# A change to a kernel

A Trainium2 kernel in raw Bass. Each change is traced through the code before it is run; then its result is given, and at the end why.

## The kernel

This version passes the check below. Parts that the changes do not touch are left out, as marked.

~~~python
from contextlib import ExitStack
import concourse.bass as bass
from concourse import mybir
F32 = mybir.dt.float32
BF16 = mybir.dt.bfloat16
I32 = mybir.dt.int32
ALU = mybir.AluOpType
ACT = mybir.ActivationFunctionType
AX = mybir.AxisListType
P = 128
B, S, H = 8, 512, 256
NH, HD = 16, 16
T = B * S
NT = T // P
QT = S // P
HC = H // P
# ... lines 17 to 30 left out
RB = 8
NS, RANK, TAPS = 16, 64, 4
BCR = 2 * NS
# ... lines 34 to 46 left out
def rows(v, n):
    return v.rearrange("(a n) -> a n", a=1).to_broadcast([P, n])
def build_attention(nc, sems, x, cf, cb, d, eps, way, rest, x_rest):
# ... lines 50 to 56 left out
    with ExitStack() as ctx:
        def sb(name, shape, dt=F32):
            return ctx.enter_context(nc.sbuf_tensor(name, shape, dt))
        def ps(name, shape):
            return ctx.enter_context(nc.psum_tensor(name, shape, F32))
        used = []
        def sem(name):
            used.append(sems.enter_context(nc.semaphore(name)))
            return used[-1]
# ... lines 66 to 75 left out
        xT = sb("at_xT", [P, HC, S])
        qk32 = sb("qk32", [P, 4, S])
        parts = sb("parts", [P, SPLITS, 4, S], BF16)
        KS = [sb(f"KS{i}", [MROWS, NH, S], BF16) for i in range(2)]
        QS = [sb(f"QS{i}", [MROWS, NH, S], BF16) for i in range(2)]
        V = [sb(f"V{i}", [P, QT, NH, HG]) for i in range(2)]
        rowmax = sb("rowmax", [P, QT, NH])
        m32 = sb("m32", [NH, S])
        mparts = sb("mparts", [NH, SPLITS, S], BF16)
        probs = [sb(f"probs{i}", [P, PTW]) for i in range(2)]
        recip = sb("recip", [P, 2, QT, 4])
        oT = sb("oT", [P, S])
        attn = sb("attn", [P, QT, H])
        attnT = sb("attnT", [P, HC, S])
        scr = nc.dram_tensor("qk_parts", [2, SPLITS, 4, P, S], BF16).ap()
# ... lines 91 to 134 left out
        def schedule(eng, norm, project, values, maxima, attend):
            for b in range(2):
                norm(b)
                project(b, b)
                values(b, b)
            maxima(0, 0)
            attend(0, 0, True, True)
            with eng.Fori(0, (B - 4) // 2) as it:
                for par in range(2):
                    attend(2 * it + 1 + par, 1 - par, True, True)
            attend(B - 3, 1, True, True)
            attend(B - 2, 0, True, False)
            attend(B - 1, 1, False, False)
# ... lines 148 to 159 left out
        def _(sp):
# ... lines 161 to 167 left out
            def store_parts(b, par):
                split, read = b + 1, 16 * 12 * (b - 1)
                sp.compute_val(read)
                sp.wait_ge(qk_part3, split)
# ... lines 172 to 201 left out
            schedule(sp, norm, project, values, maxima, attend)
        @block.gpsimd
        def _(pool):
# ... lines 205 to 221 left out
            schedule(pool, norm, project, values, maxima, attend)
            way.scatter(pool, B - 1, (B - 1) % 2)
        @block.scalar
        def _(act):
# ... lines 226 to 230 left out
            def turned(b):
                for c in range(HC):
                    act.wait_ge(xT_psum, HC * b + c + 1)
                    nc.scalar.copy(xT[:, c, :], misc[1 - c][:, :]).then_inc(xT_ready, 1)
# ... lines 235 to 253 left out
            def second_part(b):
                act.wait_ge(m_rest1, b + 1)
                nc.scalar.copy(mparts[:, 1, :], m32[:, :]).then_inc(m_part2, 1)
# ... lines 257 to 259 left out
            def group_out(b, g):
# ... lines 261 to 263 left out
                nc.scalar.copy(oT[:, :], O[:, :]).then_inc(oT_evac, 1)
            def attend(b, par, nxt, more):
                for h in range(NH):
                    if h >= 2:
                        act.wait_ge(pv_done, NH * b + h - 1)
                    elif not isinstance(b, int) or b >= 1:
# ... lines 270 to 294 left out
                for c in range(HC):
                    act.wait_ge(aT_psum, HC * b + c + 1)
                    nc.scalar.copy(attnT[:, c, :], misc[1 - c][:, :]).then_inc(aT_evac, 1)
            nc.scalar.preload_act_table_set(LN_EXP)
            act.wait_ge(w_in, 16 * NW)
            schedule(act, norm, project, values, maxima, attend)
# ... lines 301 to 303 left out
        def _(dve):
# ... lines 305 to 315 left out
            def normalize(b):
# ... lines 317 to 319 left out
                for i in range(QT):
                    last = nc.vector.tensor_scalar(xh[:, i, :], x[:, QT * b + i, :], mv[:, i, 0:1], rstd[:, i:i + 1],
                                                   ALU.subtract, ALU.mult)
                last.then_inc(xh_ready, 1)
            def values(b, par):
                if not isinstance(b, int) or b >= 2:
                    dve.wait_ge(pv_done, NH * (b - 1))
                for n in range(2):
                    dve.wait_ge(v_psum, 2 * b + n + 1)
                    nc.vector.tensor_tensor(
                        V[par][:, 2 * n:2 * n + 2, :, 0:HD],
                        misc[1 - n][:, :].rearrange("p (i h e) -> p i h e", i=2, h=NH),
                        vbias[:, :].rearrange("p (a h e) -> p a h e", a=1, h=NH).to_broadcast([P, 2, NH, HD]),
                        ALU.add).then_inc(v_evac, 1)
# ... lines 334 to 338 left out
            def split(b, step):
# ... lines 340 to 342 left out
                elif step == 1:
# ... lines 344 to 351 left out
            def project(b, par):
                for step in range(3):
                    split(b, step)
# ... lines 355 to 357 left out
            def group(b, g):
# ... lines 359 to 365 left out
                nc.vector.tensor_tensor(a, o[:, :, :, 0:HD],
                                        recip[:, g % 2].rearrange("p i (h a) -> p i h a", a=1).to_broadcast([P, QT, 4, HD]),
                                        ALU.mult).then_inc(o_read, 1)
            def attend(b, par, nxt, more):
                for h in range(NH):
# ... lines 371 to 377 left out
                    if more and h in SPLIT_SLOTS:
                        split(b + 2, SPLIT_SLOTS.index(h))
# ... lines 380 to 391 left out
                for n in range(2):
# ... lines 393 to 395 left out
                    nc.vector.tensor_tensor(xb, xb, pair, ALU.add).then_inc(wo_evac, 1)
                    dve.wait_ge(wo_evac, 2 * b + n + 1)
                    nc.vector.tensor_tensor(
                        xb, xb, obias[:, :].rearrange("p (a e) -> p a e", a=1).to_broadcast([P, 2, H]),
                        ALU.add).then_inc(wo_sum, 1)
# ... lines 401 to 409 left out
            schedule(dve, norm, project, values, maxima, attend)
# ... lines 411 to 416 left out
        def _(pe):
# ... lines 418 to 479 left out
            def scores(b, par, h, ahead):
                for n, kts in enumerate(((0,), (1,), (2, 3))):
# ... lines 482 to 486 left out
                    for kt in kts:
                        w = S - kt * P
                        nc.tensor.matmul(sc[n][:, at:at + w], KS[par][:, h, kt * P:(kt + 1) * P], QS[par][:, h, kt * P:S],
# ... lines 490 to 493 left out
            def weigh(b, par, h, ahead):
# ... lines 495 to 498 left out
                for kt in range(QT):
                    if kt == 1:
                        ahead(1)
                    last = nc.tensor.matmul(O[r, kt * P:S], V[par][:, kt, h, :], probs[h % 2][:, KOFF[kt]:KOFF[kt] + S - kt * P],
                                            start=kt == 0, stop=kt == QT - 1, skip_group_check=True)
                last.then_inc(pv_done, 1)
            def turn_heads(b, g, more):
# ... lines 506 to 511 left out
                elif g >= 2:
# ... lines 513 to 518 left out
            def attend(b, par, nxt, more):
                pe.wait_ge(m_stacked, 16 * SPLITS * (b + 1))
                for h in range(NH):
# ... lines 522 to 539 left out
                    if not isinstance(b, int) or b >= 1:
# ... lines 541 to 548 left out
                        if h == 4:
                            way.count(pe, b - 1)
# ... lines 551 to 576 left out
            schedule(pe, norm, project, values, maxima, attend)
# ... lines 578 to 580 left out
            way.count(pe, B - 1)
    return used + way.used
class Router:
    CHOOSE, PLACE = 12, 9
    def __init__(self, nc, keep_sems, keep, tag, x, cf, eps, zero, xs, scattered):
        def sb(name, shape, dt=F32):
            return keep.enter_context(nc.sbuf_tensor(f"{tag}_{name}", shape, dt))
        self.tag, self.zero, self.scattered = tag, zero, scattered
        self.router = sb("router", [P, HC, E])
        self.slots = [sb(f"slots{c}", [P, NT], I32) for c in range(2)]
        self.weights = [sb(f"weights{c}", [P, NT]) for c in range(2)]
# ... lines 592 to 594 left out
        self.slotr = sb("slotr", [P, 2, NT])
        self.gap = sb("gap", [P, NT])
        self.router_in, self.step_end, self.pads_ready, self.gap_ready, self.ratio_ready = (
            keep_sems.enter_context(nc.semaphore(f"{tag}_{name}"))
# ... lines 599 to 607 left out
        self.tiles = cf[:, CF_TB:CF_TB + MTILES * E].rearrange("p (t e) -> p t e", e=E)
    def begin(self, sems, ctx, turn_banks, logit_bank, xT=None):
        nc = self.nc
        def sb(name, shape, dt=F32):
            return ctx.enter_context(nc.sbuf_tensor(f"{self.tag}_{name}", shape, dt))
        def sem(name):
            self.used.append(sems.enter_context(nc.semaphore(f"{self.tag}_{name}")))
            return self.used[-1]
# ... lines 616 to 623 left out
        self.xT = sb("xT", [P, HC, S]) if xT is None else xT
# ... lines 625 to 629 left out
        self.both = sb("both", [P, QT, E])
# ... lines 631 to 650 left out
    def end(self, ctx):
        nc = self.nc
        def sb(name, shape, dt=F32):
            return ctx.enter_context(nc.sbuf_tensor(f"{self.tag}_{name}", shape, dt))
        self.gap1 = sb("gap1", [P, NT])
# ... lines 656 to 662 left out
        self.cmp = sb("cmp", [P, 2, NT, E - 1])
        self.less = sb("less", [P, 2, NT])
# ... lines 665 to 678 left out
    def normalize(self, dve, r, par):
# ... lines 680 to 682 left out
        for i in range(QT):
            last = nc.vector.tensor_scalar(self.xh[par][:, i, :], self.x[:, QT * r + i, :], self.mv[:, i, 0:1],
                                           self.rstd[:, i:i + 1], ALU.subtract, ALU.mult)
# ... lines 686 to 689 left out
    def choose(self, dve, r):
# ... lines 691 to 696 left out
        def over_e(a):
            return a.rearrange("p (t a) -> p t a", a=1).to_broadcast([P, QT, E])
        dve.wait_ge(self.routed, r + 1)
        then(nc.vector.tensor_copy(self.lg[:, :, :], self.logit_bank[:, 0:QT * E].rearrange("p (t e) -> p t e", e=E)))
        for c in range(2):
            then(nc.vector.tensor_reduce(self.top[c][:, :], self.lg[:, :, :], AX.X, ALU.max))
            then(nc.vector.tensor_tensor(self.tmp[:, :, :], self.lg[:, :, :], over_e(self.top[c][:, :]), ALU.is_equal))
            then(nc.vector.tensor_tensor(self.tmp[:, :, :], self.tmp[:, :, :], self.iota, ALU.mult))
            then(nc.vector.tensor_reduce(self.pick[:, :], self.tmp[:, :, :], AX.X, ALU.min))
            then(nc.vector.tensor_tensor(self.hot[c][:, :, :], self.iota, over_e(self.pick[:, :]), ALU.is_equal))
            if c == 0:
                then(nc.vector.scalar_tensor_tensor(out=self.lg[:, :, :], in0=self.hot[0][:, :, :], scalar=-BIG,
                                                    in1=self.lg[:, :, :], op0=ALU.mult, op1=ALU.add))
        assert k == self.CHOOSE
        nc.vector.tensor_tensor(self.both[:, :, :], self.hot[0][:, :, :], self.hot[1][:, :, :], ALU.add).then_inc(self.both_ready, 1)
        nc.vector.tensor_tensor(self.gap[:, bass.ds(QT * r, QT)], self.top[1][:, :], self.top[0][:, :],
                                ALU.subtract).then_inc(self.gap_ready, 1)
    def place(self, dve, r, par):
# ... lines 715 to 723 left out
        then(nc.vector.tensor_tensor_scan(self.run[:, :, :].rearrange(flat), self.fresh, self.total[:, :, :].rearrange(flat), 0.0,
                                          ALU.mult, ALU.add))
        then(nc.vector.tensor_tensor(self.run[:, :, :], self.run[:, :, :],
                                     self.free[:, :].rearrange("p (e a) -> p e a", a=1).to_broadcast([P, E, QT]), ALU.add))
        then(nc.vector.tensor_copy(self.free[:, :], self.run[:, :, QT - 1]))
        then(nc.vector.tensor_tensor(self.run[:, :, :], self.run[:, :, :], self.total[:, :, :], ALU.subtract))
        ins = nc.vector.tensor_tensor(self.place_[:, :, :], self.logit_bank[:, 128:128 + QT * E].rearrange("p (t e) -> p t e", e=E),
                                      self.run[:, :, :].rearrange("p e t -> p t e"), ALU.add)
        ins.then_inc(self.placed, 1)
        dve.wait_ge(self.placed, r + 1)
        for c in range(2):
            then(nc.vector.tensor_tensor(self.tmp[:, :, :], self.hot[c][:, :, :], self.place_[:, :, :], ALU.mult))
            then(nc.vector.tensor_reduce(self.slotf[:, c, :], self.tmp[:, :, :], AX.X, ALU.add))
        assert k == self.CHOOSE + self.PLACE
        nc.vector.tensor_copy(self.slot_now[par][:, :, :], self.slotf[:, :, :]).then_inc(self.slot_ready, 1)
        for c in range(2):
            nc.vector.tensor_scalar(self.slotr[:, c, bass.ds(QT * r, QT)], self.slotf[:, c, :], 0.0, None, ALU.add)
    def finish_dve(self, dve):
        nc = self.nc
        done = 1
        def then(ins):
            nonlocal done
            done += 1
            ins.then_inc(self.step_end, 1)
            dve.wait_ge(self.step_end, done)
        then(nc.vector.tensor_tensor(self.padf[:, :], self.free[:, :], self.part.to_broadcast([P, E]), ALU.add))
        nc.vector.tensor_copy(self.pads[:, :], self.padf[:, :]).then_inc(self.pads_ready, 1)
        then(nc.vector.tensor_tensor(self.padded[:, :], self.free[:, :], self.region, ALU.subtract))
        then(nc.vector.tensor_scalar(self.padded[:, :], self.padded[:, :], 1.0 / P, (P - 1) / (2.0 * P), ALU.mult, ALU.add))
        then(nc.vector.tensor_scalar(self.padded[:, :], self.padded[:, :], MAGIC, MAGIC, ALU.add, ALU.subtract))
        then(nc.vector.tensor_scalar(self.padded[:, :], self.padded[:, :], float(P), None, ALU.mult))
        then(nc.vector.tensor_tensor_scan(self.ends[:, :], self.ones[:, 0:E], self.padded[:, :], 0.0, ALU.mult, ALU.add))
        then(nc.vector.tensor_tensor(self.tcmp[:, :, :], self.tiles,
                                     self.ends[:, :].rearrange("p (a e) -> p a e", a=1).to_broadcast([P, MTILES, E]), ALU.is_ge))
        then(nc.vector.tensor_reduce(self.tsum[:, :], self.tcmp[:, :, :], AX.X, ALU.add))
        then(nc.vector.tensor_scalar(self.tile_expert[:, :], self.tsum[:, :], float(E - 1), None, ALU.min))
        then(nc.vector.tensor_scalar(self.delta[:, :], self.padded[:, :], -1.0, float(CAP), ALU.mult, ALU.add))
        shape = [P, 2, NT, E - 1]
        then(nc.vector.tensor_tensor(self.cmp[:, :, :, :], self.slotr[:, :, :].rearrange("p c (t a) -> p c t a", a=1).to_broadcast(shape),
                                     self.region[:, 1:E].rearrange("p (a b e) -> p a b e", a=1, b=1).to_broadcast(shape), ALU.is_ge))
        then(nc.vector.tensor_tensor(self.cmp[:, :, :, :], self.cmp[:, :, :, :],
                                     self.delta[:, 0:E - 1].rearrange("p (a b e) -> p a b e", a=1, b=1).to_broadcast(shape), ALU.mult))
        then(nc.vector.tensor_reduce(self.less[:, :, :], self.cmp[:, :, :, :], AX.X, ALU.add))
        for c in range(2):
            then(nc.vector.tensor_tensor(self.slots[c][:, :], self.slotr[:, c, :], self.less[:, c, :], ALU.subtract))
        then(nc.vector.scalar_tensor_tensor(out=self.delta[:, E - 1:E], in0=self.ends[:, E - 1:E], scalar=-float(ROUTED),
                                            in1=self.delta[:, E - 1:E], op0=ALU.add, op1=ALU.add))
        then(nc.vector.tensor_tensor(self.tcmp[:, :, :], self.tcmp[:, :, :],
                                     self.delta[:, :].rearrange("p (a e) -> p a e", a=1).to_broadcast([P, MTILES, E]), ALU.mult))
        then(nc.vector.tensor_reduce(self.tsum[:, :], self.tcmp[:, :, :], AX.X, ALU.add))
        then(nc.vector.tensor_tensor(self.tile_row[:, :], self.tsum[:, :], self.tiles[:, :, 0], ALU.add))
        dve.wait_ge(self.ratio_ready, 1)
        then(nc.vector.tensor_scalar(self.gap1[:, :], self.gap[:, :], 1.0, None, ALU.add))
        then(nc.vector.reciprocal(self.weights[0][:, :], self.gap1[:, :]))
        then(nc.vector.tensor_tensor(self.weights[1][:, :], self.gap[:, :], self.weights[0][:, :], ALU.mult))
# ... lines 779 to 784 left out
    def turned_out(self, act, r):
        for c in range(HC):
            act.wait_ge(self.turned, HC * r + c + 1)
            self.nc.scalar.copy(self.xT[:, c, :], self.turn_banks[c][:, :]).then_inc(self.xT_ready, 1)
# ... lines 789 to 805 left out
    def count(self, pe, r):
        pe.wait_ge(self.both_ready, r + 1)
        b = self.both[:, :, :].rearrange("p t e -> p (t e)")
        self.nc.tensor.matmul(self.logit_bank[:, 128:128 + QT * E], self.earlier, b, start=True, stop=True)
        self.nc.tensor.matmul(self.logit_bank[:, 256:256 + QT * E], self.ones, b, start=True, stop=True).then_inc(self.counted, 1)
    def _tick(self, n):
        return self.nc.gpsimd.tensor_tensor(self.tick[:, n:n + 1], self.part, self.part, ALU.mult)
# ... lines 813 to 826 left out
    def finish_pool(self, pool):
# ... lines 828 to 831 left out
        pool.wait_ge(self.scattered, 16 * (2 * NT + E))
def build_experts(nc, sems, tag, cf, weights, weights_in, w_in, xs, ys, tile_expert, tile_row, stored):
    ident = cf[:, CF_ID:CF_ID + P]
    w1, w3, w2 = weights
    with ExitStack() as ctx:
        def sb(name, shape, dt=F32):
            return ctx.enter_context(nc.sbuf_tensor(f"{tag}_{name}", shape, dt))
        def ps(name, shape):
            return ctx.enter_context(nc.psum_tensor(f"{tag}_{name}", shape, F32))
        def sem(name):
            return sems.enter_context(nc.semaphore(f"{tag}_{name}"))
# ... lines 843 to 893 left out
        def _(act):
            nc.scalar.preload_act_table(ACT.Silu)
            def copy_x(t, par):
                act.wait_ge(x_turned, t + 1)
                nc.scalar.copy(xT[par][:, :, :], xT_p[:, 0:HC * P].rearrange("p (c t) -> p c t", c=HC)).then_inc(xT_ready, 1)
            def tile(t, par, more=True):
# ... lines 900 to 904 left out
                nc.scalar.copy(hT[par][:, :, :], hT_p[:, :, :]).then_inc(hT_ready, 1)
# ... lines 906 to 912 left out
        def _(dve):
# ... lines 914 to 916 left out
            def gated(t, par):
                dve.wait_ge(up_done, t + 1)
                dve.wait_ge(silu_done, t + 1)
                nc.vector.tensor_tensor(hid[par][:, :], gate[par][:, :], up_p[par][:, :], ALU.mult).then_inc(hid_ready, 1)
# ... lines 921 to 924 left out
            def round_(it):
                for n in range(LB):
# ... lines 927 to 930 left out
                    elif not isinstance(it, int):
# ... lines 932 to 997 left out
class Gather:
    def __init__(self, nc, sems, ctx, tag, x, ys, way, fetched):
        self.nc, self.x, self.ys, self.way, self.fetched = nc, x, ys, way, fetched
        self.got = ctx.enter_context(nc.sbuf_tensor(f"{tag}_got", [P, RB, 2, H], F32))
        self.first = sems.enter_context(nc.semaphore(f"{tag}_first"))
        self.added = sems.enter_context(nc.semaphore(f"{tag}_added"))
    def fetch(self, pool, tiles):
        for t in tiles:
            if t >= RB:
                pool.wait_ge(self.added, t - RB + 1)
            for c in range(2):
# ... lines 1009 to 1016 stand in the diff
            self.nc.vector.scalar_tensor_tensor(out=self.x[:, t, :], in0=self.got[:, t % RB, 0, :],
                                                scalar=self.way.weights[0][:, t:t + 1], in1=self.x[:, t, :],
                                                op0=ALU.mult, op1=ALU.add).then_inc(self.first, 1)
        for t in tiles:
            dve.wait_ge(self.first, t + 1)
            self.nc.vector.scalar_tensor_tensor(out=self.x[:, t, :], in0=self.got[:, t % RB, 1, :],
                                                scalar=self.way.weights[1][:, t:t + 1], in1=self.x[:, t, :],
                                                op0=ALU.mult, op1=ALU.add).then_inc(self.added, 1)
def build_combine(nc, sems, tag, x, ys, way, fetched, out):
    with ExitStack() as ctx:
        gather = Gather(nc, sems, ctx, tag, x, ys, way, fetched)
# ... lines 1028 to 1030 left out
        def _(pool):
            gather.fetch(pool, range(NT))
        @block.vector
        def _(dve):
            for t in range(NT):
                gather.add(dve, [t])
        @block.sync
        def _(sp):
            for t in range(0, NT, 2):
                sp.wait_ge(gather.added, t + 2)
                sp.dma_start(out[:, t:t + 2, :], x[:, t:t + 2, :]).then_inc(written, 16)
            sp.wait_ge(written, 16 * (NT // 2))
# ... lines 1043 to 1048 stand in the diff
            return ctx.enter_context(nc.sbuf_tensor(f"ma_{name}", shape, dt))
        def ps(name, shape):
            return ctx.enter_context(nc.psum_tensor(f"ma_{name}", shape, F32))
        def sem(name):
            return sems.enter_context(nc.semaphore(f"ma_{name}"))
        convw = sb("convw", [P, HC, TAPS])
        convb = sb("convb", [P, HC])
        wdt = sb("wdt", [P, HC, RANK])
        wdt2 = sb("wdt2", [RANK, H])
        dtb = sb("dtb", [P, HC])
        wbc = sb("wbc", [P, HC, SPLITS * BCR])
        A = sb("A", [P, HC, NS])
# ... lines 1061 to 1068 left out
        xp = sb("xp", [P, HC, TAPS - 1 + S])
        xc = [sb(f"xc{i}", [P, HC, S]) for i in range(2)]
        low = sb("low", [RANK, S])
        mag = sb("mag", [P, HC, S])
        ez = sb("ez", [P, HC, S])
        up = sb("up", [P, HC, S])
        pos = sb("pos", [P, HC, S])
        dt = [sb(f"dt{i}", [P, HC, S]) for i in range(2)]
        dtx = [sb(f"dtx{i}", [P, HC, S]) for i in range(2)]
        bc32 = sb("bc32", [SPLITS * BCR, S])
        bcs = [sb(f"bcs{i}", [SPLITS * BCR, S], BF16) for i in range(2)]
        dA = [sb(f"dA{i}", [P, HC, S]) for i in range(AHEAD)]
        dBx = [sb(f"dBx{i}", [P, HC, S]) for i in range(2)]
# ... lines 1082 to 1087 stand in the diff
        pp = [ps(f"pp{i}", [P, 512]) for i in range(2)]
        w_in = sem("w_in")
        setup = sem("setup")
        a_exp = sem("a_exp")
        stat_done = sem("stat_done")
        var_ready = sem("var_ready")
        ln_done = sem("ln_done")
        rstd_ready = sem("rstd_ready")
        xh_ready = sem("xh_ready")
        turned = sem("turned")
        xp_ready = sem("xp_ready")
        conv_done = sem("conv_done")
# ... lines 1100 to 1104 left out
        bc_rest1 = sem("bc_rest1")
        bc_part2 = sem("bc_part2")
        bc_ready = sem("bc_ready")
        z_done = sem("z_done")
        z_read = sem("z_read")
        exp_z = sem("exp_z")
        one_z = sem("one_z")
        soft_step = sem("soft_step")
        log_z = sem("log_z")
        dt_ready = sem("dt_ready")
        dtx_ready = sem("dtx_ready")
        spread_B = sem("spread_B")
# ... lines 1117 to 1122 stand in the diff
        y_ready = sem("y_ready")
# ... lines 1124 to 1129 stand in the diff
            for b in range(2):
                for n in sorted(norm):
                    norm[n](b, b)
                if b == 0:
                    for n in sorted(prepare):
                        prepare[n](0, 0)
            start()
            states(0, 0, True, True)
            with eng.Fori(0, (B - 4) // 2) as it:
                for par in range(2):
                    states(2 * it + 1 + par, 1 - par, True, True)
            states(B - 3, 1, True, True)
            states(B - 2, 0, True, False)
            states(B - 1, 1, False, False)
        def between(n, b, par, nxt, more, norm, prepare):
            if nxt and n in prepare:
                prepare[n](b + 1, 1 - par)
# ... lines 1147 to 1152 left out
            sp.dma_start(convw[:, :, :], d["conv_w"].rearrange(by_half, p=P)).then_inc(w_in, 16)
            sp.dma_start(convb[:, :], d["conv_b"]).then_inc(w_in, 16)
            sp.dma_start(wdt[:, :, :], d["x_proj_dt_w"].rearrange(by_half, p=P)).then_inc(w_in, 16)
            sp.dma_start(wdt2[:, :], d["dt_proj_w"]).then_inc(w_in, 16)
            sp.dma_start(dtb[:, :], d["dt_proj_b"]).then_inc(w_in, 16)
            sp.dma_start(wbc[:, :, :], d["BC_proj_w"].rearrange(by_half, p=P)).then_inc(w_in, 16)
            sp.dma_start(A[:, :, :], d["A_log"].rearrange(by_half, p=P)).then_inc(w_in, 16)
            sp.dma_start(D[:, :], d["D_param"]).then_inc(w_in, 16)
        @block.gpsimd
        def _(pool):
            def soft(b, par):
# ... lines 1164 to 1170 stand in the diff
                pool.wait_ge(soft_step, 3 * b + 2)
                nc.gpsimd.tensor_tensor(mag[:, :, :], mag[:, :, :], ez[:, :, :], ALU.add).then_inc(soft_step, 1)
                pool.wait_ge(soft_step, 3 * b + 3)
                nc.gpsimd.tensor_tensor(dt[par][:, :, :], mag[:, :, :], pos[:, :, :], ALU.add).then_inc(dt_ready, 1)
                pool.wait_ge(dt_ready, b + 1)
                nc.gpsimd.tensor_tensor(dtx[par][:, :, :], dt[par][:, :, :], xc[par][:, :, :], ALU.mult).then_inc(dtx_ready, 1)
            def split(b, par):
                pool.wait_ge(bc_copied, b + 1)
                nc.gpsimd.tensor_tensor(bc32[:, :], bc32[:, :], bcs[par][:, :], ALU.subtract).then_inc(bc_rest1, 1)
                pool.wait_ge(bc_part2, b + 1)
# ... lines 1181 to 1195 stand in the diff
            nc.scalar.preload_act_table_set(LN_EXP)
            act.wait_ge(w_in, 16 * NW)
            nc.scalar.activation(A[:, :, :], A[:, :, :], ACT.Exp).then_inc(a_exp, 1)
            def inv_std(b, par):
                act.wait_ge(var_ready, b + 1)
                nc.scalar.activation(lnvar[:, :], mv[:, :, 1], ACT.Ln, bias=eps[:, 0:1]).then_inc(ln_done, 1)
                act.wait_ge(ln_done, b + 1)
                nc.scalar.activation(rstd[:, :], lnvar[:, :], ACT.Exp, scale=-0.5).then_inc(rstd_ready, 1)
            def turn(b, par):
                for c in range(HC):
                    act.wait_ge(turned, HC * b + c + 1)
                    nc.scalar.copy(xp[:, c, TAPS - 1:], pp[c][:, :]).then_inc(xp_ready, 1)
# ... lines 1208 to 1215 left out
            def low_rank(b, par):
                act.wait_ge(low_done, b + 1)
                nc.scalar.copy(low[:, :], pp[0][0:RANK, :]).then_inc(low_ready, 1)
                act.wait_ge(bc_done, b + 1)
                if not isinstance(b, int) or b >= 2:
                    act.wait_ge(spread_C, NS * (b - 1))
                if not isinstance(b, int) or b >= 1:
                    act.wait_ge(bc_ready, b)
                nc.scalar.copy(bcs[par][:, :], pp[1][0:SPLITS * BCR, :])
                nc.scalar.copy(bc32[:, :], pp[1][0:SPLITS * BCR, :]).then_inc(bc_copied, 1)
            def second_part(b, par):
                act.wait_ge(bc_rest1, b + 1)
                nc.scalar.copy(bcs[par][BCR:2 * BCR], bc32[BCR:2 * BCR])
                nc.scalar.copy(bcs[par][2 * BCR:3 * BCR], bc32[2 * BCR:3 * BCR]).then_inc(bc_part2, 1)
# ... lines 1230 to 1239 left out
                nc.scalar.activation(up[:, :, :], ez[:, :, :], ACT.Identity, bias=1.0).then_inc(one_z, 1)
                act.wait_ge(one_z, b + 1)
                nc.scalar.activation(mag[:, :, :], up[:, :, :], ACT.Ln).then_inc(log_z, 1)
            norm = {14: inv_std}
            prepare = {4: turn, 7: conv, 9: low_rank, 10: second_part, 11: softplus}
            def states(b, par, nxt, more):
                act.wait_ge(dt_ready, b + 1)
                for n in range(NS):
                    g = NS * b + n
                    if n >= AHEAD or not isinstance(b, int) or b >= 1:
                        act.wait_ge(scanned, g - AHEAD + 1)
# ... lines 1251 to 1256 stand in the diff
                            way2.inv_std(act, b - 1)
                        if n == 13:
                            way2.turned_out(act, b - 1)
            act.wait_ge(setup, 1)
            schedule(act, norm, prepare, lambda: None, states)
            way2.inv_std(act, B - 1)
            way2.turned_out(act, B - 1)
        @block.vector
        def _(dve):
            nc.vector.memset(xp[:, :, 0:TAPS - 1], 0.0)
            for i in range(AHEAD):
                nc.vector.memset(dA[i][:, :, 0:1], 0.0)
            dve.wait_ge(w_in, 16 * NW)
            for c in range(HC):
                for k in range(TAPS):
                    nc.vector.tensor_scalar(taps[:, c, k, :], ident, convw[:, c, k:k + 1], None, ALU.mult)
# ... lines 1273 to 1280 stand in the diff
                dve.wait_ge(stat_done, b + 1)
                nc.vector.memset(pause[:, :], 0.0)
                for i in range(QT):
                    last = nc.vector.bn_aggr(mv[:, i, :], stats[:, i, :])
                last.then_inc(var_ready, 1)
            def normalize(b, par):
                dve.wait_ge(rstd_ready, b + 1)
                if not isinstance(b, int) or b >= 1:
                    dve.wait_ge(turned, HC * b)
                for i in range(QT):
                    last = nc.vector.tensor_scalar(xh[:, i, :], x[:, QT * b + i, :], mv[:, i, 0:1], rstd[:, i:i + 1],
# ... lines 1292 to 1300 stand in the diff
                dve.wait_ge(spread_B, g + 1)
# ... lines 1302 to 1315 stand in the diff
                nc.vector.tensor_tensor(hC[n % 2][:, :, :], hs[n % 2][:, :, :], both(bC[n % 2]), ALU.mult).then_inc(hC_ready, 1)
            def start():
                drive(0, 0, 0)
                scan(0, 0, 0)
            def states(b, par, nxt, more):
                for n in range(NS):
                    if n:
                        drive(b, par, n)
                        scan(b, par, n)
# ... lines 1325 to 1333 stand in the diff
                            dve.wait_ge(y_added, HC * b)
                            nc.vector.memset(pause[:, :], 0.0)
                            way2.stats(dve, b - 1)
                        if n == 6:
                            way2.normalize(dve, b - 1, 1 - par)
                        if n == 14:
                            way2.choose(dve, b - 1)
                        if n == 15:
                            way2.place(dve, b - 1, 1 - par)
                if nxt:
                    drive(b + 1, 1 - par, 0)
                dve.wait_ge(summed, NS * (b + 1))
                if not isinstance(b, int) or b >= 1:
                    dve.wait_ge(y_turned, HC * b)
                for c in range(HC):
                    last = nc.vector.scalar_tensor_tensor(out=yT[:, c, :], in0=xc[par][:, c, :], scalar=D[:, c:c + 1],
                                                          in1=yp[:, c, :], op0=ALU.mult, op1=ALU.add)
                last.then_inc(y_ready, 1)
                if nxt:
                    scan(b + 1, 1 - par, 0)
                for c in range(HC):
                    dve.wait_ge(y_turned, HC * b + c + 1)
# ... lines 1356 to 1363 stand in the diff
            way2.normalize(dve, B - 1, (B - 1) % 2)
            way2.choose(dve, B - 1)
            way2.place(dve, B - 1, (B - 1) % 2)
        @block.tensor
        def _(pe):
            def turn(b, par):
                pe.wait_ge(xh_ready, b + 1)
                if not isinstance(b, int) or b >= 2:
                    pe.wait_ge(y_added, HC * (b - 1))
                elif b == 1:
                    pe.wait_ge(z_read, HC)
                for c in range(HC):
# ... lines 1376 to 1378 left out
            def conv(c):
                def step(b, par):
                    pe.wait_ge(xp_ready, HC * (b + 1))
                    for k in range(TAPS):
                        last = nc.tensor.matmul(pp[c][:, :], taps[:, c, k, :], xp[:, c, k:k + S], start=k == 0, stop=k == TAPS - 1)
# ... lines 1384 to 1389 left out
                last.then_inc(low_done, 1)
                for c in range(HC):
                    last = nc.tensor.matmul(pp[1][0:SPLITS * BCR, :], wbc[:, c, :], xc[par][:, c, :], start=c == 0, stop=c == HC - 1)
                last.then_inc(bc_done, 1)
            def zed(b, par):
                pe.wait_ge(low_ready, b + 1)
                pe.wait_ge(bc_copied, b + 1)
                for c in range(HC):
                    nc.tensor.matmul(pp[c][:, :], wdt2[:, c * P:(c + 1) * P], low[:, :], start=True, stop=True).then_inc(z_done, 1)
            prepare = {1: turn, 4: conv(0), 5: conv(1), 7: low_rank, 9: zed}
            def spread(b, par, n):
                g = NS * b + n
# ... lines 1402 to 1417 stand in the diff
                    last = nc.tensor.matmul(yp[:, c, :], ident, hC[n % 2][:, c, :], start=n == 0, stop=n == NS - 1)
                last.then_inc(summed, 1)
            def states(b, par, nxt, more):
                for n in range(NS):
                    if n < NS - 1:
                        spread(b, par, n + 1)
                    elif nxt:
                        spread(b + 1, 1 - par, 0)
                    between(n, b, par, nxt, more, {}, prepare)
                    add_up(b, par, n)
                    if not isinstance(b, int) or b >= 1:
                        if n == 12:
# ... lines 1430 to 1436 left out
                        if n == 14:
                            way2.count(pe, b - 1)
# ... lines 1439 to 1450 left out
            schedule(pe, {}, prepare, lambda: spread(0, 0, 0), states)
# ... lines 1452 to 1454 left out
            way2.count(pe, B - 1)
def build_ffn(nc, sems, tag, cf, weights_in, xs, ys, way, stored):
    with ExitStack() as ctx:
        def sb(name, shape):
            return ctx.enter_context(nc.sbuf_tensor(f"{tag}_{name}", shape, F32))
# ... lines 1460 to 1476 left out
def build_layers(nc, hidden, cf_in, cb_in, attention_in, mamba_in, ffn_in, out):
# ... lines 1478 to 1481 left out
    ys = nc.dram_tensor("expert_rows_out", [MTILES * P, H], F32).ap()
    with ExitStack() as sems, ExitStack() as ctx:
        x = ctx.enter_context(nc.sbuf_tensor("x", [P, NT, H], F32))
# ... lines 1485 to 1492 left out
        pool_dmas = [(sems.enter_context(nc.semaphore(f"scattered_{tag}")),
                      [sems.enter_context(nc.semaphore(f"stored_{tag}_{i}")) for i in range(LB)],
                      [sems.enter_context(nc.semaphore(f"fetched_{tag}_{i}")) for i in range(RB)]) for tag in ("f1", "f2")]
        with nc.Block() as block:
            @block.sync
            def _(sp):
# ... lines 1499 to 1502 left out
                sp.dma_start(xs[E * CAP:ROWS].rearrange(token_major, p=P),
                             zero[:, :, :].to_broadcast([P, SPARE, H])).then_inc(cleared, 16)
# ... lines 1505 to 1552 left out
def kernel(**inputs):
# ... lines 1554 to 1585 left out
    out = nc.dram_tensor("out_0_dram", (B, S, H), _mybir.dt.from_np(_np.dtype("float32")), kind="ExternalOutput").ap()
# ... lines 1587 to 1589 left out
~~~

## The check

Each version is built for the chip and then run in the instruction-level simulator with its race detector on. The run must end, and the outputs must be finite and agree with the reference within bounds. A version can fail by a data race, a semaphore race, a deadlock, NaN or inf, wrong values, a read of memory that it has not written, or a refusal by the build. The simulator fills memory that was never written with NaN and refuses most reads of bytes that still belong to an earlier tile. The race detector takes semaphore waits and drains, with what follows from them, as order. Queue order serves between TensorE's matmuls and transposes, except in the row-tile case below; on another engine it does not order a compute instruction's write after an earlier compute instruction's read, whatever the distance. It also counts as data races, when nothing orders them, two engines on one PSUM bank and 32-partition quadrant, reads included; two matmuls from different row tiles of one tiling mode into one bank and quadrant; and two Pool instructions in which different Q7 cores both read or both write the same 16 partitions, the cores being counted from each operand's start partition. A wait on an engine's compute instruction covers its earlier compute instructions. Most reads of SBUF or PSUM bytes last written under another tensor's name are refused, padding included.

## Change 1, to the kernel above

~~~diff
--- before.py
+++ after.py
@@ -1009,8 +1009,9 @@
                 pool.indirect_dma_start(out=self.got[:, t % RB, c, :], out_offset=None, in_=self.ys,
                                         in_offset=bass.IndirectOffsetOnAxis(ap=self.way.slots[c][:, t:t + 1], axis=0)
                                         ).then_inc(self.fetched[t % RB], 16)
+    def settle(self, pool, tiles):
         for n in range(RB):
-            pool.wait_ge(self.fetched[n], 32 * (tiles[-1] + 1) // RB)
+            pool.wait_ge(self.fetched[n], 32 * len(range(n, tiles, RB)))
     def add(self, dve, tiles):
         for t in tiles:
             dve.wait_ge(self.fetched[t % RB], 32 * (t // RB + 1))
@@ -1043,6 +1044,8 @@
 def build_mamba(nc, sems, x, cf, cb, d, eps, ys, way1, fetched, way2):
     ident = cf[:, CF_ID:CF_ID + P]
     AHEAD = 4
+    POOL_DRIVES = (4, 6, 8, 10)
+    POOL_READS = (3, 5, 7, 9)
     ones = cf[:, CF_ONE:CF_ONE + 1].rearrange("p (a t) -> p a t", a=1).to_broadcast([P, HC, S])
     with ExitStack() as ctx:
         def sb(name, shape, dt=F32):
@@ -1082,6 +1085,8 @@
         hs = [sb(f"hs{i}", [P, HC, S]) for i in range(2)]
         hC = [sb(f"hC{i}", [P, HC, S]) for i in range(2)]
         yT = sb("yT", [P, HC, S])
+        sB = [sb(f"sB{i}", [P, S]) for i in range(2)]
+        sC = [sb(f"sC{i}", [P, S]) for i in range(2)]
         bB = [ps(f"bB{i}", [P, 512]) for i in range(2)]
         bC = [ps(f"bC{i}", [P, 512]) for i in range(2)]
         yp = ps("yp", [P, HC, 512])
@@ -1117,6 +1122,10 @@
         spread_C = sem("spread_C")
         dA_ready = sem("dA_ready")
         dBx_ready = sem("dBx_ready")
+        dBx_pool = sem("dBx_pool")
+        hC_pool = sem("hC_pool")
+        B_copied = sem("B_copied")
+        C_copied = sem("C_copied")
         scanned = sem("scanned")
         hC_ready = sem("hC_ready")
         summed = sem("summed")
@@ -1124,6 +1133,28 @@
         y_turned = sem("y_turned")
         y_added = sem("y_added")
         NW = 8
+        def both(bank):
+            return bank[:, :].rearrange("p (a t) -> p a t", a=1).to_broadcast([P, HC, S])
+        def count(b, n, states):
+            return len(states) * b + sum(k <= n for k in states)
+        def others(states):
+            return [n for n in range(NS) if n not in states]
+        def driven(b, n):
+            if n < 0:
+                return driven(b - 1, n + NS)
+            if n in POOL_DRIVES:
+                return dBx_pool, count(b, n, POOL_DRIVES)
+            return dBx_ready, count(b, n, others(POOL_DRIVES))
+        def was_read(b, n):
+            if n < 0:
+                return was_read(b - 1, n + NS)
+            if n in POOL_READS:
+                return hC_pool, count(b, n, POOL_READS)
+            return hC_ready, count(b, n, others(POOL_READS))
+        def bank_read(n, b, states, copied, done):
+            if n < 0:
+                return bank_read(n + NS, b - 1, states, copied, done)
+            return (copied, count(b, n, states)) if n in states else done(b, n)
         gather = Gather(nc, sems, ctx, "f1", x, ys, way1, fetched)
         way2.begin(sems, ctx, pp, pp[0])
         def schedule(eng, norm, prepare, start, states):
@@ -1164,7 +1195,8 @@
                 pool.wait_ge(log_z, b + 1)
                 if not isinstance(b, int) or b >= 2:
                     pool.wait_ge(dA_ready, NS * (b - 1))
-                    pool.wait_ge(dBx_ready, NS * (b - 1))
+                    pool.wait_ge(*driven(b - 2, NS - 1))
+                    pool.wait_ge(*driven(b - 2, POOL_DRIVES[-1]))
                 nc.gpsimd.tensor_tensor(up[:, :, :], up[:, :, :], ones, ALU.subtract).then_inc(soft_step, 1)
                 pool.wait_ge(soft_step, 3 * b + 1)
                 nc.gpsimd.tensor_tensor(ez[:, :, :], ez[:, :, :], up[:, :, :], ALU.subtract).then_inc(soft_step, 1)
@@ -1181,15 +1213,34 @@
                 r = slice(2 * BCR, 3 * BCR)
                 nc.gpsimd.tensor_tensor(bcs[par][r], bc32[r], bcs[par][r], ALU.subtract).then_inc(bc_ready, 1)
                 pool.wait_ge(bc_ready, b + 1)
-            prepare = {0: split, 1: soft}
+            prepare = {7: split, 11: soft}
             def states(b, par, nxt, more):
-                for n in range(2):
+                for n in range(NS):
+                    if n + 1 in POOL_DRIVES:
+                        m = n + 1
+                        pool.wait_ge(scanned, NS * b + m - 1)
+                        pool.wait_ge(B_copied, count(b, m, POOL_DRIVES))
+                        nc.gpsimd.tensor_tensor(dBx[m % 2][:, :, :], dtx[par][:, :, :], both(sB[POOL_DRIVES.index(m) % 2]),
+                                                ALU.mult).then_inc(dBx_pool, 1)
+                    if n in POOL_READS:
+                        pool.wait_ge(scanned, NS * b + n + 1)
+                        pool.wait_ge(C_copied, count(b, n, POOL_READS))
+                        pool.wait_ge(summed, NS * b + n - 1)
+                        nc.gpsimd.tensor_tensor(hC[n % 2][:, :, :], hs[n % 2][:, :, :], both(sC[POOL_READS.index(n) % 2]),
+                                                ALU.mult).then_inc(hC_pool, 1)
+                        pool.wait_ge(*was_read(b, n))
+                    if isinstance(b, int) and b == 0:
+                        if n < 12:
+                            gather.fetch(pool, range(2 * QT + 2 * n, 2 * QT + 2 * n + 2))
+                        if n in prepare:
+                            gather.settle(pool, 2 * QT + 2 * n + 2)
                     between(n, b, par, nxt, more, {}, prepare)
                 if not isinstance(b, int) or b >= 1:
                     way2.scatter(pool, b - 1, 1 - par)
             way2.start_pool(pool)
             gather.fetch(pool, range(2 * QT))
-            schedule(pool, {}, prepare, lambda: gather.fetch(pool, range(2 * QT, NT)), states)
+            gather.settle(pool, 2 * QT)
+            schedule(pool, {}, prepare, lambda: None, states)
             way2.scatter(pool, B - 1, (B - 1) % 2)
         @block.scalar
         def _(act):
@@ -1251,6 +1302,18 @@
                     for c in range(HC):
                         last = nc.scalar.activation(dA[n % AHEAD][:, c, 1:], dt[par][:, c, 1:], ACT.Exp, scale=A[:, c, n:n + 1])
                     last.then_inc(dA_ready, 1)
+                    if n in POOL_DRIVES:
+                        k = POOL_DRIVES.index(n)
+                        act.wait_ge(spread_B, g + 1)
+                        if k >= 2 or not isinstance(b, int) or b >= 1:
+                            act.wait_ge(dBx_pool, count(b, n, POOL_DRIVES) - 2)
+                        nc.scalar.copy(sB[k % 2][:, :], bB[n % 2][:, :]).then_inc(B_copied, 1)
+                    if n in POOL_READS:
+                        k = POOL_READS.index(n)
+                        act.wait_ge(spread_C, g + 1)
+                        if k >= 2 or not isinstance(b, int) or b >= 1:
+                            act.wait_ge(hC_pool, count(b, n, POOL_READS) - 2)
+                        nc.scalar.copy(sC[k % 2][:, :], bC[n % 2][:, :]).then_inc(C_copied, 1)
                     between(n, b, par, nxt, more, norm, prepare)
                     if not isinstance(b, int) or b >= 1:
                         if n == 5:
@@ -1273,8 +1336,11 @@
             dve.wait_ge(a_exp, 1)
             nc.vector.tensor_scalar(A[:, :, :], A[:, :, :], -1.0, None, ALU.mult).then_inc(setup, 1)
             def norm_stats(b, par):
+                if isinstance(b, int) and b < 2:
+                    gather.add(dve, range(QT * b, QT * b + QT))
+                    dve.wait_ge(gather.added, QT * b + QT)
                 if isinstance(b, int) and b == 2:
-                    dve.wait_ge(gather.added, NT - 2)
+                    dve.wait_ge(gather.added, NT - 4)
                 for i in range(QT):
                     last = nc.vector.bn_stats(stats[:, i, :], x[:, QT * b + i, :])
                 last.then_inc(stat_done, 1)
@@ -1292,9 +1358,9 @@
                                                    ALU.subtract, ALU.mult)
                 last.then_inc(xh_ready, 1)
             norm = {11: norm_stats, 15: normalize}
-            def both(bank):
-                return bank[:, :].rearrange("p (a t) -> p a t", a=1).to_broadcast([P, HC, S])
             def drive(b, par, n):
+                if n in POOL_DRIVES:
+                    return
                 g = NS * b + n
                 if n == 0:
                     dve.wait_ge(dtx_ready, b + 1)
@@ -1302,14 +1368,18 @@
                 nc.vector.tensor_tensor(dBx[n % 2][:, :, :], dtx[par][:, :, :], both(bB[n % 2]), ALU.mult).then_inc(dBx_ready, 1)
             def scan(b, par, n):
                 g = NS * b + n
-                dve.wait_ge(dBx_ready, g + 1)
+                dve.wait_ge(*driven(b, n))
                 dve.wait_ge(dA_ready, g + 1)
+                if n - 2 in POOL_READS:
+                    dve.wait_ge(*was_read(b, n - 2))
                 flat = "p c t -> p (c t)"
                 nc.vector.tensor_tensor_scan(hs[n % 2][:, :, :].rearrange(flat), dA[n % AHEAD][:, :, :].rearrange(flat),
                                              dBx[n % 2][:, :, :].rearrange(flat), 0.0, ALU.mult, ALU.add).then_inc(scanned, 1)
             def read(b, par, n):
                 g = NS * b + n
                 dve.wait_ge(scanned, g + 1)
+                if n in POOL_READS:
+                    return
                 dve.wait_ge(spread_C, g + 1)
                 if n >= 2 or not isinstance(b, int) or b >= 1:
                     dve.wait_ge(summed, g - 1)
@@ -1325,9 +1395,9 @@
                     read(b, par, n)
                     between(n, b, par, nxt, more, norm, {})
                     if isinstance(b, int) and b == 0:
-                        if n < 12:
-                            gather.add(dve, range(2 * QT + 2 * n, 2 * QT + 2 * n + 2))
-                        else:
+                        if 1 <= n < 13:
+                            gather.add(dve, range(2 * QT + 2 * n - 2, 2 * QT + 2 * n))
+                        elif n == 13:
                             dve.wait_ge(gather.added, NT)
                     else:
                         if n == 3:
@@ -1356,8 +1426,6 @@
                     xb = x[:, bass.ds(QT * b, QT), c * P:(c + 1) * P]
                     nc.vector.tensor_tensor(xb, xb, pp[c][:, :].rearrange("p (i e) -> p i e", i=QT), ALU.add).then_inc(y_added, 1)
             way2.start_dve(dve)
-            gather.add(dve, range(2 * QT))
-            dve.wait_ge(gather.added, 2 * QT)
             schedule(dve, norm, {}, start, states)
             dve.wait_ge(y_added, HC * B)
             way2.stats(dve, B - 1)
@@ -1402,16 +1470,15 @@
                 if n == 0:
                     pe.wait_ge(bc_ready, b + 1)
                 if n >= 2 or not isinstance(b, int) or b >= 1:
-                    pe.wait_ge(dBx_ready, g - 1)
+                    pe.wait_ge(*bank_read(n - 2, b, POOL_DRIVES, B_copied, driven))
                 sel = cb[0:SPLITS * BCR, CB_SEL + n * P:CB_SEL + (n + 1) * P]
                 nc.tensor.matmul(bB[n % 2][:, :], sel, bcs[par][:, :], start=True, stop=True).then_inc(spread_B, 1)
                 if n >= 2 or not isinstance(b, int) or b >= 1:
-                    pe.wait_ge(hC_ready, g - 1)
+                    pe.wait_ge(*bank_read(n - 2, b, POOL_READS, C_copied, was_read))
                 sel = cb[0:SPLITS * BCR, CB_SEL + (NS + n) * P:CB_SEL + (NS + n + 1) * P]
                 nc.tensor.matmul(bC[n % 2][:, :], sel, bcs[par][:, :], start=True, stop=True).then_inc(spread_C, 1)
             def add_up(b, par, n):
-                g = NS * b + n
-                pe.wait_ge(hC_ready, g + 1)
+                pe.wait_ge(*was_read(b, n))
                 if n == 0 and (not isinstance(b, int) or b >= 1):
                     pe.wait_ge(y_ready, b)
                 for c in range(HC):
~~~

### Trace

1. Hunks in diff order.
- `fetch` loses its closing waits. `settle(pool, tiles)` waits `fetched[n]` for `32 * len(range(n, tiles, RB))`. `build_combine` also uses `fetch`.
- `POOL_DRIVES = (4, 6, 8, 10)` and `POOL_READS = (3, 5, 7, 9)` are added.
- `sB[2]` and `sC[2]`, each [P, 512] fp32, are new.
- Semaphores `dBx_pool`, `hC_pool`, `B_copied`, `C_copied` are new.
- Helpers `both`, `count`, `others`, `driven`, `was_read`, `bank_read` are added.
- `soft` gets two waits in place of `dBx_ready`.
- Pool `states` runs 16 steps with drives into `dBx`, reads into `hC`, fetches and settles. `split` moves to slot 7, `soft` to slot 11.
- ACT copies `bB` to `sB` and `bC` to `sC`.
- DVE: gather adds move into `norm_stats` and slots 1 to 12; `drive`, `scan`, `read` skip or wait for Pool.
- PE `spread` and `add_up` use the new waits.

2. Counts. DVE drives 0,1,2,3,5,7,9,11..15 give 12 increments of `dBx_ready` per batch. `driven(0,3)` is 4, `driven(0,5)` is 5, `driven(1,0)` is 13, each the increment of that drive. `driven(0,4)` is `dBx_pool` 1, `driven(1,10)` is 8. `hC_ready` comes from reads 0,1,2,4,6,8,10..15, also 12: `was_read(0,4)` is 4. `was_read(0,3)` is `hC_pool` 1. In `soft` with b=2, `driven(0,15)` is 12 and `driven(0,10)` is 4: all of batch 0. Exact.

3. `dBx`. Is Pool drive m ordered after scan m-2? `pool.wait_ge(scanned, NS * b + m - 1)` with m=4, b=0 is 3, so scan 2 is done; it read `dBx[0]`. The scan takes `driven(b, n)` first. DVE's drive 12 reuses `dBx[0]` after `read(11)` waited `scanned` 12, past scan 10. Pool reads `dtx[par]` with no `dtx_ready` wait of its own. But `scanned` 3 follows scan 0, whose `dBx_ready` wait follows drive 0, which waited `dtx_ready`. Closed by that chain.

4. `hs`. The old `dBx_ready` wait in `scan` covered earlier DVE reads too; for n=4,6,8,10 it is now a Pool semaphore. Does scan 4, writing `hs[0]`, still follow DVE `read(2)`? Scan 3 waits `dBx_ready` for drive 3, issued after `read(2)`, and a wait on an instruction covers earlier ones. Scans 6, 8, 10 use drives 5, 7, 9 the same way. Odd scans 5, 7, 9, 11 overwrite what Pool reads 3, 5, 7, 9 took: `if n - 2 in POOL_READS: dve.wait_ge(*was_read(b, n - 2))` closes it. `read` keeps its `scanned` wait before returning, so scan after scan stays ordered.

5. `hC`. Pool read 3 writes `hC[1]` after `summed` 2, which is add_up 0 and 1. DVE read 11 waits `summed` 10, past add_up 9, which waited `was_read(b, 9)`. `add_up` drops `g`; its printed body does not use it.

6. Staging and PSUM. ACT drive copy k=2 (n=8, b=0) waits `dBx_pool` 3-2=1, so drive 4 has read `sB[0]`. At b=1, k=0: 5-2=3, drive 8 of batch 0, the last user of `sB[0]`. `sC` has the same arithmetic with `hC_pool`. Pool waits `B_copied` or `C_copied` first, so no unwritten read. PE spread 6 waits `bank_read(4)` = `B_copied` 1 before rewriting `bB[0]`; spread 5 waits `C_copied` 1 for `bC[1]`. For n=0, b=1, `bank_read(-2)` becomes slot 14 of batch 0 with `driven` 11 and `was_read` 11, the true counts. ACT copies wait `spread_B` or `spread_C` at g+1, and DVE does not touch those banks for those slots. No bank meeting of two engines.

7. Legality. Pool operands `dtx`, `sB`, `hs`, `sC`, `dBx`, `hC` are all SBUF; the Trainium skill's PSUM page bars GpSimd from PSUM, and the copies through ACT respect this. All start at partition 0. The second op of `split` starts at partition 64, so its Q7 cores differ. Before it stand `pool.wait_ge(*was_read(b, n))` at n=7, covering read 7 and drive 8, and in batch 0 `gather.settle`, covering indirect DMAs. `bc_part2` follows `bc_rest1`, and `bc_ready` is waited after it, so later full-width operations follow.

8. Deadlock around slot 7. Pool at n=7 does drive 8, read 7, then `split`, which needs `bc_copied` (ACT n=9) and `bc_part2` (ACT n=10). ACT n=9 needs spread 9 (PE n=8), which follows add_up 7, which needs Pool read 7: already issued. `low_done` comes from PE n=7. ACT n=10 first copies `bB` for slot 10: spread 10 at PE n=9 precedes `zed` and needs `B_copied` of 8 and DVE read 8. Scan 8 needs Pool drive 8, already issued. The `dBx_pool` wait is for drive 6. `second_part` then sees `bc_rest1`. No ring. Drive 10 and read 9 follow at Pool n=9; scan 9 needs only `was_read` 7. `soft` at 11 needs `log_z`, from ACT n=11 after PE `zed` at n=9.

9. Deadlock in other slots. Pool n=3: drive 4 needs ACT n=4's copy, which needs spread 4 at PE n=3, ahead of add_up 3. Read 3 comes next and frees add_up 3. The same holds at n=5. Pool's closing `scatter(b - 1)` waits on DVE place at n=15 of batch b, which needs none of Pool's next batch. The body of `scatter` is left out.

10. Gather. Pool n fetches 8+2n and 9+2n, needing `added` up to 2n+2. DVE n adds 6+2n and 7+2n, giving `added` 8+2n. Pool n=11 needs 24, reached at DVE n=8. DVE n=9 needs tiles 24, 25, fetched at Pool n=8 after `split`; step 8 showed `split` needs DVE only to read 8, before that add. DVE n=12 adds 30, 31; n=13 waits 32. `norm_stats(2)` at n=11 waits `NT - 4` = 28, and adds through n=10 give 28: tight but met. `norm_stats(0)` and `(1)` wait 4 and 8 before `bn_stats`. Settles: 8 gives 32, 24 gives 96, 32 gives 128, each equal to issued DMAs.

11. Does `build_combine` lose completion? DVE waits each `fetched[t % RB]` for all 32 tiles, and SP waits `added`. Reuse waits `added`, after DVE waited both increments, so no mixed increments. Closed.

12. Space grows by 8 KiB per partition. The total cannot be formed because router, weight and `cf` sizes are left out; PSUM stays at 8 banks. Four semaphores are added, with the total unseen.

13. Weighing: no fault found. The riskiest new access is Pool's read of `hs[n % 2]` against scan n+2, closed by `dve.wait_ge(*was_read(b, n - 2))`; the next is DVE's read 2 against scan 4, closed by scan 3's wait on drive 3. Space and unseen Pool code remain as residual risk. The forecast is a pass.

Verdict before the run: it passes the check (chance of passing: 82 in 100).

### Result

The version passed the check.

## Why change 1 passed

A near version deadlocked:

~~~text
DeadlockException: Deadlock detected!
simulate(): machine quiescent with 46 timeline(s) still parked — deadlock:
  core 0 I-10908: parked on SemWait { wait: SyncWait { sync_type: semaphore, id: 238, ant_name: Some("ma_dBx_pool"), wait_mode: sem_ge_imm, wait_value: Some(1), wait_reg: None }, receive_overhead_ns: 11 }
  core 0 I-12745: parked on SemWait { wait: SyncWait { sync_type: semaphore, id: 239, ant_name: Some("ma_hC_pool"), wait_mode: sem_ge_imm, wait_value: Some(1), wait_reg: None }, receive_overhead_ns: 29 }
[cut]
~~~

From that version to this one:

~~~diff
--- before.py
+++ after.py
@@ -1010,6 +1010,7 @@
                                         in_offset=bass.IndirectOffsetOnAxis(ap=self.way.slots[c][:, t:t + 1], axis=0)
                                         ).then_inc(self.fetched[t % RB], 16)
+    def settle(self, pool, tiles):
         for n in range(RB):
-            pool.wait_ge(self.fetched[n], 32 * (tiles[-1] + 1) // RB)
+            pool.wait_ge(self.fetched[n], 32 * len(range(n, tiles, RB)))
     def add(self, dve, tiles):
         for t in tiles:
@@ -1229,4 +1230,9 @@
                                                 ALU.mult).then_inc(hC_pool, 1)
                         pool.wait_ge(*was_read(b, n))
+                    if isinstance(b, int) and b == 0:
+                        if n < 12:
+                            gather.fetch(pool, range(2 * QT + 2 * n, 2 * QT + 2 * n + 2))
+                        if n in prepare:
+                            gather.settle(pool, 2 * QT + 2 * n + 2)
                     between(n, b, par, nxt, more, {}, prepare)
                 if not isinstance(b, int) or b >= 1:
@@ -1234,5 +1240,6 @@
             way2.start_pool(pool)
             gather.fetch(pool, range(2 * QT))
-            schedule(pool, {}, prepare, lambda: gather.fetch(pool, range(2 * QT, NT)), states)
+            gather.settle(pool, 2 * QT)
+            schedule(pool, {}, prepare, lambda: None, states)
             way2.scatter(pool, B - 1, (B - 1) % 2)
         @block.scalar
@@ -1334,5 +1341,5 @@
                     dve.wait_ge(gather.added, QT * b + QT)
                 if isinstance(b, int) and b == 2:
-                    dve.wait_ge(gather.added, NT - 2)
+                    dve.wait_ge(gather.added, NT - 4)
                 for i in range(QT):
                     last = nc.vector.bn_stats(stats[:, i, :], x[:, QT * b + i, :])
@@ -1389,7 +1396,7 @@
                     between(n, b, par, nxt, more, norm, {})
                     if isinstance(b, int) and b == 0:
-                        if n < 12:
-                            gather.add(dve, range(2 * QT + 2 * n, 2 * QT + 2 * n + 2))
-                        else:
+                        if 1 <= n < 13:
+                            gather.add(dve, range(2 * QT + 2 * n - 2, 2 * QT + 2 * n))
+                        elif n == 13:
                             dve.wait_ge(gather.added, NT)
                     else:
~~~

The new risk is that DVE now needs Pool's drives and reads inside batch 0, besides its fetches, while Pool's gather needs DVE. `fetch` waits `pool.wait_ge(self.added, t - RB + 1)`, so a tile from 8 on needs an earlier add.

In the near version Pool ran `lambda: gather.fetch(pool, range(2 * QT, NT))` before its first state. Tile 24 needs `added` 17. DVE's slots 0 to 3 add tiles 8 to 15, which gives 16. At slot 4, `dve.wait_ge(*driven(b, n))` wants `dBx_pool` 1, which Pool's drive 4 raises only after that fetch. That closes a ring. I-10908, parked on `ma_dBx_pool` at 1, is likely this scan. I-12745, on `ma_hC_pool` at 1, is likely PE's `add_up` 3, since read 3 is behind the same fetch.

Here the start is `lambda: None`, and each Pool slot n fetches `range(2 * QT + 2 * n, 2 * QT + 2 * n + 2)` after its own drive and read. That needs `added` up to 2n+2. DVE slot m leaves 8+2m, so slot n-3 is enough from n=4 on, and the first 8 adds, made before the states, serve n up to 3. Pool has by then issued the drives and reads those DVE slots need.

The rule, that a wait needs an increment not queued behind it, comes from the code and the message.

On a chip. No chip run of this version is shown, and a pass in the simulator leaves that open.

The trace in hindsight. The forecast was right. Step 10 decided it, with steps 8 and 9: it paired Pool's need of 2n+2 with DVE's 8+2n, and its values 24, 28, 32, 96 and 128 recount correctly. One false clause, in step 8: "scan 9 needs only `was_read` 7". Scan 9 also waits `dBx_ready` 7, from DVE's drive 9, and `dA_ready` 10; the only wait on Pool is the one named, so the conclusion stands. Step 9's clause on `scatter` rested on a left-out body and step 12's space total could not be formed; the pass settles both for the simulator and the build.

To carry over. When work inside a loop moves to an engine that first runs a long prologue throttled by another engine's progress, check whether that progress now depends on the moved work, and compare the two counts slot by slot.
